# A change to a kernel

A Trainium2 kernel in Tile. Each change is traced through the code before it is run; then its result is given, and at the end why.

## The reference

~~~python
import numpy as np
import jax
import jax.numpy as jnp
def _softmax(x, axis=-1):
    return jax.nn.softmax(x, axis=axis)
def _gelu(x):
    return jax.nn.gelu(x, approximate=True)
def _silu(x):
    return jax.nn.silu(x)
def _sigmoid(x):
    return jax.nn.sigmoid(x)
def _layernorm(x, axis=-1, eps=1e-5):
    m = jnp.mean(x, axis=axis, keepdims=True)
    v = jnp.var(x, axis=axis, keepdims=True)
    return (x - m) / jnp.sqrt(v + eps)
def _scatter_add(tgt, idx, src, axis=0):
    return tgt.at[idx].add(src)
def _segment_sum(src, seg, n):
    return jax.ops.segment_sum(src, seg, n)
kernel_name = 'mk_adj_resnorm_d1_adj_256_13a3ee'
def setup_inputs(seed: int = 0):
    np.random.seed(seed)
    _w = jnp.asarray
    def _rec_inputs():
        import jax
        import jax.numpy as jnp
        _gk = jax.random.key(seed)
        x = 7.22e-05 + 1 * jax.random.normal(jax.random.fold_in(_gk, 1), (8, 4096, 256), jnp.float32)
        _w = (1.0 + jnp.arange(4096, dtype=jnp.float32)) ** -0.5
        _w = _w / _w.mean()
        _pij = jnp.clip(0.00195312 * _w[:, None] * _w[None, :], 0.0, 1.0)
        _a = jax.random.uniform(jax.random.fold_in(_gk, 2), (4096, 4096)) < _pij
        _a = jnp.logical_or(_a, jnp.swapaxes(_a, -1, -2))
        _a = jnp.logical_or(_a, jnp.eye(4096, dtype=bool))
        _af = _a.astype(jnp.float32)
        _af = _af * jax.random.uniform(jax.random.fold_in(_gk, 3), (4096, 4096), jnp.float32, 0.05, 0.119748)
        adj = _af
        return x, adj
    x, adj = _rec_inputs()
    def _L0_gnn_setup():
        import jax, jax.numpy as jnp
        import numpy as np
        B, N, F_IN, F_OUT = (8, 4096, 256, 256)
        key = jax.random.key(seed)
        k1, k2, k3 = jax.random.split(key, 3)
        H = jax.random.normal(k1, (B, N, F_IN), dtype=jnp.float32)
        W = jax.random.normal(k2, (F_IN, F_OUT), dtype=jnp.float32) * (1.0 / np.sqrt(F_IN))
        A = jax.random.normal(k3, (N, N), dtype=jnp.float32) * (1.414 * np.sqrt(2.0 / (N + N)))
        return {'H': H, 'W': W, 'A': A}
    _L0_gnn_all = _L0_gnn_setup()
    _L0_gnn_in = {k: v for k, v in _L0_gnn_all.items() if k in ('W', )}
    del _L0_gnn_all
    return {
        "x": x,
        "adj": adj,
        "L0_gnn_W": _L0_gnn_in["W"],
    }
def reference(x, adj, L0_gnn_W):
    import jax
    import jax.numpy as jnp
    def _L0_gnn_ref(H, W, A):
        import jax, jax.numpy as jnp
        import numpy as np
        B, N, F_IN, F_OUT = (8, 4096, 256, 256)
        HW = jnp.einsum('bnf,fo->bno', H, W)
        A_norm = jax.nn.relu((A + A.T) * 0.5)
        D = jnp.sum(A_norm, axis=1)
        D_safe = jnp.where(D > 0, D, 1.0)
        d_inv_sqrt = jnp.where(D > 0, D_safe ** (-0.5), 0.0)
        DAD = d_inv_sqrt[:, None] * A_norm * d_inv_sqrt[None, :]
        L_norm = jnp.eye(N, dtype=H.dtype) - DAD
        out = jnp.einsum('nm,bmo->bno', L_norm, HW)
        return jax.nn.relu(out)
    x = _layernorm(x + _L0_gnn_ref(x, L0_gnn_W, adj), axis=-1)
    return x
~~~

## The kernel

This version passes the check below.

~~~python
from contextlib import ExitStack, nullcontext
from itertools import chain
import concourse.bass as bass
import concourse.tile as tile
from concourse import mybir
from concourse.masks import make_identity
from concourse._compat import with_exitstack
F32 = mybir.dt.float32
AF = mybir.ActivationFunctionType
ALU = mybir.AluOpType
AX = mybir.AxisListType
BF16 = mybir.dt.bfloat16
I32 = mybir.dt.int32
U32 = mybir.dt.uint32
KINDS = [3, 1, 2, 4, 8, 12, 5, 10, 9, 6, 0]
ONE = slice(1, 5)
OFFERS = [
    (0, (1, 4), (3, 12)),
    (0, (2, 8), (3, 12)),
    (1, (1, 2), (5, 10)),
    (1, (4, 8), (5, 10)),
    (2, (1, 2), (9, 6)),
    (2, (4,), (6,)),
    (2, (8,), (9,)),
]
SEQ = [1, 2, 3, 4, 5, 6, 7, 0, *range(8, 16)]
HUB = {0, 1, 3, 6, *range(8, 15)}
CAPS = [
    [2, 3, 3, 3, 2, 1, 2, 1, 2, 1, 6],
    [1, 3, 3, 3, 2, 1, 1, 1, 2, 1, 4],
    [1, 3, 3, 2, 2, 1, 2, 2, 1, 1, 3],
    [1, 3, 3, 3, 2, 1, 1, 1, 1, 1, 2],
    [1, 3, 3, 2, 2, 2, 1, 1, 1, 1, 2],
    [1, 3, 3, 2, 2, 1, 1, 1, 1, 1, 2],
    [1, 3, 3, 2, 2, 1, 1, 1, 1, 1, 1],
    [1, 3, 3, 2, 2, 1, 1, 1, 1, 0, 2],
    [1, 1, 2, 2, 2, 1, 1, 1, 2, 1, 1],
    [1, 2, 2, 2, 2, 1, 1, 1, 1, 1, 1],
    [1, 2, 2, 2, 2, 1, 1, 1, 1, 1, 1],
    [1, 2, 2, 2, 2, 0, 1, 1, 1, 1, 1],
    [1, 2, 2, 2, 2, 1, 1, 1, 1, 0, 1],
    [1, 2, 2, 2, 2, 1, 1, 1, 1, 0, 1],
    [1, 1, 2, 2, 2, 1, 1, 1, 1, 0, 1],
    [0, 4, 4, 0, 0, 0, 0, 0, 0, 0, 1],
]
@with_exitstack
def kernel_body(
    ctx: ExitStack,
    tc: tile.TileContext,
    x: bass.AP,
    adj: bass.AP,
    w: bass.AP,
    out: bass.AP,
):
    nc = tc.nc
    B, N, F = x.shape
    FO = w.shape[1]
    P = 128
    S = 512
    A = S // P
    NS = N // S
    NB = N // P
    FC = F // P
    G = B * FO
    NU = NB // 2
    Q = 64
    QU = 4
    HOLD = 10
    RING = 12
    EPS = 1e-5
    NK = len(KINDS)
    tiles = [sum(caps) for caps in CAPS]
    first = [[sum(caps[:k]) for k in range(NK)] for caps in CAPS]
    mid = KINDS.index(4), KINDS.index(5)
    tmax = max(tiles)
    const = ctx.enter_context(tc.tile_pool(name="const", bufs=1))
    dram = ctx.enter_context(tc.tile_pool(name="dram", bufs=1, space=bass.MemoryType.DRAM))
    ident = const.tile([P, P], F32, name="ident")
    make_identity(nc, ident)
    w_sb = const.tile([P, FC, FO], F32, name="w_sb")
    nc.scalar.dma_start(w_sb, w.rearrange("(c p) o -> p c o", p=P))
    part = const.tile([P, NB, N // Q], F32, name="part")
    neg_half = const.tile([P, NB], F32, name="neg_half")
    nc.vector.memset(neg_half, -0.5)
    e = const.tile([P, NB], F32, name="e")
    r = const.tile([P, NB], F32, name="r")
    minus_r = const.tile([P, NB], F32, name="minus_r")
    a_dram = dram.tile([N + 1, N], F32, name="a_dram")
    g_dram = dram.tile([N + 1, G], F32, name="g_dram")
    zero = const.tile([NB, P], F32, name="zero")
    nc.vector.memset(zero, 0.0)
    nc.scalar.dma_start(a_dram[N : N + 1, :].rearrange("o (k q) -> (o k) q", q=P), zero)
    nc.scalar.dma_start(g_dram[N : N + 1, :].rearrange("o (k q) -> (o k) q", q=P), zero[: G // P])
    psum = ctx.enter_context(tc.tile_pool(name="psum", bufs=4, space=bass.MemoryType.PSUM))
    ipool = ctx.enter_context(tc.tile_pool(name="ipool", bufs=2))
    lists = {}
    lower = const.tile([P, P], BF16, name="lower")
    ones = const.tile([P, P], BF16, name="ones")
    nc.vector.memset(ones, 1.0)
    nc.gpsimd.affine_select(
        lower, ones, pattern=[[1, P]], compare_op=ALU.is_gt, fill=0.0, base=0, channel_multiplier=-1
    )
    iota_q = const.tile([P, P], F32, name="iota_q")
    nc.gpsimd.iota(
        iota_q, pattern=[[1, P]], base=0, channel_multiplier=0, allow_small_or_imprecise_dtypes=True
    )
    iota_p = const.tile([P, 1], F32, name="iota_p")
    nc.gpsimd.iota(
        iota_p, pattern=[[0, 1]], base=0, channel_multiplier=1, allow_small_or_imprecise_dtypes=True
    )
    jval = const.tile([P, NB], F32, name="jval")
    nc.gpsimd.iota(
        jval, pattern=[[1, NB]], base=-NB, channel_multiplier=0, allow_small_or_imprecise_dtypes=True
    )
    carry = const.tile([P, NK, NB], F32, name="carry")
    nc.vector.memset(carry, 1.0)
    nc.vector.memset(carry[:, :, 0:1], 0.0)
    kinds = const.tile([P, NK], F32, name="kinds")
    limit = const.tile([P, NU, NK], F32, name="limit")
    base = const.tile([P, NU, NK], F32, name="base")
    for k in range(NK):
        nc.gpsimd.memset(kinds[:, k : k + 1], float(KINDS[k] or -1))
        for u in range(NU):
            nc.gpsimd.memset(limit[:, u, k : k + 1], float(CAPS[u][k] * P))
            nc.gpsimd.memset(base[:, u, k : k + 1], float(first[u][k] * P + 1))
    own = const.tile([P, QU, 2], F32, name="own")
    nc.vector.memset(own, 0.0)
    for s in range(QU):
        h = slice((s % 2) * Q, (s % 2 + 1) * Q)
        nc.vector.memset(own[h, s, s // 2 : s // 2 + 1], 1.0)
    over = const.tile([P, NU], F32, name="over")
    def blocks(u):
        return min(2, NB - 1 - 2 * u)
    plan = {}
    def scan(tot, low, n, name):
        incl = ipool.tile([P, n], F32, tag=f"incl{n}", name=f"incl_{name}", bufs=1)
        nc.vector.tensor_tensor_scan(
            incl, carry.rearrange("p k m -> p (k m)")[:, :n], tot, 0.0, ALU.mult, ALU.add
        )
        pos = ipool.tile([P, n], F32, tag=f"pos{n}", name=f"pos_{name}", bufs=1)
        nc.vector.tensor_sub(pos, incl, tot)
        nc.vector.tensor_add(pos, pos, low)
        return pos, incl
    def patterns(u):
        used = ipool.tile([P, QU, NB], F32, tag="used", name=f"used_{u}", bufs=1)
        nb = blocks(u)
        if nb == 1:
            nc.vector.memset(used, 0.0)
        lo = (2 * u + 1) * 2
        nc.vector.tensor_scalar(
            used[:, : 2 * nb],
            part[:, :, lo : lo + 2 * nb].rearrange("p m s -> p s m"),
            0.0,
            None,
            ALU.is_gt,
        )
        diag = used[:, :, 2 * u + 1 : 2 * u + 1 + nb]
        nc.vector.tensor_tensor(diag, diag, own[:, :, :nb], ALU.max)
        two = ipool.tile([P, 2, NB], F32, tag="two", name=f"two_{u}", bufs=1)
        uv = used.rearrange("p (b h) m -> p b h m", b=2)
        nc.vector.scalar_tensor_tensor(two, uv[:, :, 1], 2.0, uv[:, :, 0], ALU.mult, ALU.add)
        pat = ipool.tile([P, NB], F32, tag="pat", name=f"pat_{u}")
        nc.vector.scalar_tensor_tensor(pat, two[:, 1], 4.0, two[:, 0], ALU.mult, ALU.add)
        if u in HUB:
            nc.vector.memset(pat[:, :1], 0.0)
        kind = ipool.tile([P, NK, NB], BF16, tag="kind", name=f"kind_{u}")
        nc.vector.tensor_tensor(
            kind,
            pat.unsqueeze(1).to_broadcast([P, NK, NB]),
            kinds.unsqueeze(2).to_broadcast([P, NK, NB]),
            ALU.is_equal,
        )
        plan[u] = pat, kind
    def count(u, tot, low):
        kind = plan[u][1].rearrange("p k m -> p (k m)")
        nc.tensor.matmul(tot, lhsT=ones, rhs=kind, start=True, stop=True)
        nc.tensor.matmul(low, lhsT=lower, rhs=kind, start=True, stop=True)
    def at_once(*kinds):
        at = [KINDS.index(k) for k in kinds]
        return slice(at[0], at[-1] + 1, at[-1] - at[0] or 1)
    def place(u, tot, low):
        pat, kind = plan[u]
        pos, incl = scan(tot, low, NK * NB, f"k{u}")
        yield
        pos = pos.rearrange("p (k m) -> p k m", k=NK)
        n = ONE.stop - ONE.start
        total = ipool.tile([P, NK], F32, tag="total", name=f"total_{u}", bufs=1)
        nc.vector.tensor_copy(total, incl.rearrange("p (k m) -> p k m", k=NK)[:, :, NB - 1])
        free = ipool.tile([P, NK], F32, tag="free", name=f"free_{u}", bufs=1)
        nc.vector.tensor_tensor(free, total, limit[:, u], ALU.min)
        nc.vector.tensor_add(free, free, base[:, u])
        nc.vector.tensor_tensor(total, total, limit[:, u], ALU.max)
        ends = ipool.tile([P, NK], F32, tag="ends", name=f"ends_{u}", bufs=1)
        nc.vector.tensor_add(ends, base[:, u], limit[:, u])
        upto = ipool.tile([P, 4, n], F32, tag="upto", name=f"upto_{u}", bufs=1)
        nc.vector.tensor_copy(upto[:, 0], limit[:, u, ONE])
        off = ipool.tile([P, 4, n], F32, tag="off", name=f"off_{u}", bufs=1)
        nc.vector.tensor_copy(off[:, 0], base[:, u, ONE])
        for s, ones_, twos in OFFERS:
            k, t = at_once(*ones_), at_once(*twos)
            c = slice(k.start - ONE.start, k.stop - ONE.start, k.step)
            nc.vector.tensor_sub(off[:, s + 1, c], free[:, t], upto[:, s, c])
            nc.vector.tensor_sub(upto[:, s + 1, c], ends[:, t], off[:, s + 1, c])
            nc.vector.tensor_tensor(upto[:, s + 1, c], upto[:, s + 1, c], total[:, k], ALU.min)
            nc.vector.tensor_add(free[:, t], upto[:, s + 1, c], off[:, s + 1, c])
        upper = ipool.tile([P, NK], F32, tag="upper", name=f"upper_{u}", bufs=1)
        nc.vector.tensor_copy(upper, limit[:, u])
        nc.vector.tensor_copy(upper[:, ONE], upto[:, 3])
        fits = ipool.tile([P, NK, NB], F32, tag="fits", name=f"fits_{u}", bufs=1)
        nc.vector.tensor_tensor(
            fits, pos, upper.unsqueeze(2).to_broadcast([P, NK, NB]), ALU.is_lt
        )
        step = ipool.tile([P, 3, n], F32, tag="step", name=f"step_{u}", bufs=1)
        nc.vector.tensor_sub(step, off[:, 1:], off[:, :3])
        way = ipool.tile([P, n, NB], F32, tag="way", name=f"way_{u}", bufs=1)
        for s in range(3):
            more = way if s == 0 else ipool.tile([P, QU, NB], F32, tag="used", name=f"more_{u}_{s}", bufs=1)
            nc.vector.tensor_tensor(
                more, pos[:, ONE], upto[:, s].unsqueeze(2).to_broadcast([P, n, NB]), ALU.is_ge
            )
            nc.vector.tensor_tensor(
                more, more, step[:, s].unsqueeze(2).to_broadcast([P, n, NB]), ALU.mult
            )
            if s > 0:
                nc.vector.tensor_add(way, way, more)
        nc.vector.tensor_add(pos[:, ONE], pos[:, ONE], way)
        nc.vector.tensor_tensor(fits, fits, kind, ALU.mult)
        nc.vector.tensor_tensor(
            pos, pos, base[:, u].unsqueeze(2).to_broadcast([P, NK, NB]), ALU.add
        )
        nc.vector.tensor_tensor(pos, pos, fits, ALU.mult)
        slot = ipool.tile([P, NB], F32, tag="slot", name=f"slot_{u}", bufs=4)
        nc.vector.tensor_reduce(slot, pos.rearrange("p k m -> p m k"), AX.X, ALU.add)
        none = ipool.tile([P, NB], F32, tag="none", name=f"none_{u}", bufs=1)
        nc.vector.tensor_scalar(none, slot, 0.0, None, ALU.is_equal)
        rest = ipool.tile([P, NB], BF16, tag="rest", name=f"rest_{u}", bufs=4)
        nc.vector.scalar_tensor_tensor(rest, pat, 0.0, none, ALU.is_gt, ALU.mult)
        plan[u] = slot, rest
    def count_rest(u, tot, low):
        rest = plan[u][1]
        nc.tensor.matmul(tot, lhsT=ones, rhs=rest, start=True, stop=True)
        nc.tensor.matmul(low, lhsT=lower, rhs=rest, start=True, stop=True)
    def place_rest(u, tot, low):
        slot, rest = plan[u]
        pos, incl = scan(tot, low, NB, f"r{u}")
        yield
        room = CAPS[u][KINDS.index(0)] * P
        nc.vector.tensor_scalar(over[:, u : u + 1], incl[:, NB - 1 : NB], float(room), None, ALU.is_gt)
        fits = ipool.tile([P, NB], F32, tag="fits1", name=f"fits1_{u}", bufs=1)
        nc.vector.scalar_tensor_tensor(fits, pos, float(room), rest, ALU.is_lt, ALU.mult)
        nc.vector.scalar_tensor_tensor(
            pos, pos, float(first[u][KINDS.index(0)] * P + 1), fits, ALU.add, ALU.mult
        )
        nc.vector.tensor_add(slot, slot, pos)
        ip = ipool.tile([P, NB], I32, tag="ip", name=f"ip_{u}", bufs=1)
        nc.vector.tensor_scalar(ip, slot, -1.0, None, ALU.add)
        digit = ipool.tile([P, NB], I32, tag="digit", name=f"digit_{u}", bufs=1)
        at = ipool.tile([P, 2, NB], F32, tag="at", name=f"at_{u}", bufs=4)
        nc.vector.tensor_single_scalar(digit, ip, 7, ALU.arith_shift_right)
        nc.vector.tensor_copy(at[:, 0], digit)
        nc.vector.tensor_single_scalar(digit, ip, P - 1, ALU.bitwise_and)
        nc.vector.tensor_copy(at[:, 1], digit)
        plan[u] = at
    def spread(u, hot, inn, val):
        at, t = plan[u], tiles[u]
        plan[u] = hot, val
        for m in range(0, NB, NB // 4):
            ms = slice(m, m + NB // 4)
            nc.vector.tensor_tensor(
                hot[:, ms],
                iota_q.unsqueeze(1).to_broadcast([P, NB // 4, P]),
                at[:, 1, ms].unsqueeze(2).to_broadcast([P, NB // 4, P]),
                ALU.is_equal,
            )
            yield
        nc.vector.tensor_tensor(
            inn[:, :, :t],
            iota_q[:, :t].unsqueeze(1).to_broadcast([P, NB, t]),
            at[:, 0, :].unsqueeze(2).to_broadcast([P, NB, t]),
            ALU.is_equal,
        )
        nc.vector.tensor_tensor(
            val[:, :, 0, :t], inn[:, :, :t], jval.unsqueeze(2).to_broadcast([P, NB, t]), ALU.mult
        )
        nc.vector.tensor_scalar(val[:, :, 1, :t], inn[:, :, :t], iota_p, None, ALU.mult)
    def collect(u, pl):
        hot, val = plan[u]
        for m in range(NB):
            nc.tensor.matmul(
                pl,
                lhsT=hot[:, m, :],
                rhs=val[:, m, :, : tiles[u]],
                start=(m == 0),
                stop=(m == NB - 1),
            )
    def index(u, pl):
        t = tiles[u]
        low = ipool.tile([P, tmax], F32, tag="low", name=f"low_{u}")
        nc.vector.tensor_copy(low[:, :t], pl[:, 1, :])
        nc.vector.scalar_tensor_tensor(low[:, :t], pl[:, 0, :], float(P), low[:, :t], ALU.mult, ALU.add)
        gi = ipool.tile([P, tmax], U32, tag="gi", name=f"gi_{u}", bufs=3)
        nc.vector.tensor_scalar(gi[:, :t], low[:, :t], float(N), None, ALU.add)
        ai = ipool.tile([P, tmax], U32, tag="ai", name=f"ai_{u}", bufs=3)
        m0, m1 = first[u][mid[0]], first[u][mid[1]]
        if blocks(u) == 1:
            m0 = m1 = t
        for ts, n, k in (
            (slice(0, m0), NB, 2 * u + 1),
            (slice(m0, m1), NB, 2 * u + 2),
            (slice(m1, t), NU, u),
        ):
            if ts.start == ts.stop:
                continue
            nc.vector.tensor_scalar(
                ai[:, ts], low[:, ts], float(n), float(N * n + k), ALU.mult, ALU.add
            )
        plan[u] = gi, ai
        yield
    def run(steps):
        for _ in steps:
            pass
    blocks_pool = ctx.enter_context(tc.tile_pool(name="adj", bufs=4))
    with (
        tc.tile_pool(name="sym", bufs=3) as spool,
        tc.tile_pool(name="xin", bufs=2) as xpool,
        tc.tile_pool(name="stat1", bufs=2) as stat1,
        ExitStack() as holds,
    ):
        hpool = {
            m: holds.enter_context(tc.tile_pool(name=f"hold_{m}", bufs=1)) for m in range(NB - HOLD, NB)
        }
        strips = holds.enter_context(tc.tile_pool(name="strips", bufs=10))
        def load_adj(i, j):
            t = blocks_pool.tile([P, A, S], F32, tag="adj", name=f"adj_{i}_{j}")
            nc.sync.dma_start(
                t,
                adj[i * S : (i + 1) * S, j * S : (j + 1) * S].rearrange("(a p) s -> p a s", p=P),
            )
            return t
        def symmetrise(i, j, tij, tji, sym):
            for a in range(A):
                pt = psum.tile([P, S], F32, tag="b0", name=f"tr_{i}_{j}_{a}")
                for c in range(A):
                    ins = nc.tensor.transpose(
                        pt[:, c * P : (c + 1) * P], tji[:, c, a * P : (a + 1) * P], ident
                    )
                done_pe.append(ins.ins)
                nc.vector.tensor_add(sym[:, a, :], pt, tij[:, a, :])
                yield
        def keep(i, j, sym, diag):
            nc.scalar.activation(sym, sym, AF.Relu, scale=0.5)
            nc.vector.tensor_reduce(
                part[:, i * A : (i + 1) * A, j * S // Q : (j + 1) * S // Q],
                sym.rearrange("p a (c q) -> p a c q", q=Q),
                AX.X,
                ALU.add,
            )
            nc.scalar.dma_start(
                a_dram[i * S : (i + 1) * S, j * S : (j + 1) * S].rearrange("(a p) s -> p a s", p=P), sym
            )
            if i == j:
                for a in range(A):
                    nc.gpsimd.tensor_copy(diag[:, a, :], sym[:, a, a * P : (a + 1) * P])
        def degrees(i):
            ms = slice(i * A, (i + 1) * A)
            deg = stat1.tile([P, A], F32, tag="deg", name=f"deg_{i}")
            none = stat1.tile([P, A], F32, tag="none", name=f"none_{i}")
            nc.vector.tensor_reduce(deg, part[:, ms, :], AX.X, ALU.add)
            nc.vector.tensor_scalar(none, deg, 0.0, None, ALU.is_le)
            nc.vector.tensor_add(e[:, ms], deg, none)
            nc.gpsimd.tensor_tensor(r[:, ms], e[:, ms], neg_half[:, :A], ALU.pow)
            nc.vector.tensor_scalar(minus_r[:, ms], r[:, ms], -1.0, None, ALU.mult)
        def lower_diagonal(i, diag):
            ms = slice(i * A, (i + 1) * A)
            minus_e = stat1.tile([P, A], F32, tag="minus_e", name=f"minus_e_{i}")
            nc.vector.tensor_scalar(minus_e, e[:, ms], -1.0, None, ALU.mult)
            for a in range(A):
                m = i * A + a
                nc.vector.scalar_tensor_tensor(
                    diag[:, a, :], ident, minus_e[:, a : a + 1], diag[:, a, :], ALU.mult, ALU.add
                )
                nc.gpsimd.dma_start(
                    a_dram[m * P : (m + 1) * P, m * P : (m + 1) * P], diag[:, a, :]
                )
        held = {}
        lead = [psum.tile([P, S], F32, tag="b1", name=f"lead_{c}") for c in range(G // S)]
        done = []
        done_pe = []
        waiting = []
        loads = []
        def load(t, source):
            with tc.issue_after(loads[-1]) if loads else nullcontext():
                loads.append(nc.gpsimd.dma_start(t, source).ins)
        def fetch(m):
            t = strips.tile([P, P], F32, tag="strip", name=f"strip_{m}")
            load(t, a_dram[m * P : (m + 1) * P, :P])
            return t
        def multiply(m, g, strip):
            for c in range(G // S):
                nc.tensor.matmul(
                    lead[c],
                    lhsT=strip,
                    rhs=g[:, c * S : (c + 1) * S],
                    start=not done,
                    stop=len(done) == NB - 1,
                    skip_group_check=True,
                )
                yield
            done.append(m)
        def form(m, known, alone=False):
            H = B // 2
            xin = []
            for h in range(2):
                t = xpool.tile([P, H, F], F32, tag="xin", name=f"xin_{m}_{h}", bufs=3)
                source = x[h * H : (h + 1) * H, m * P : (m + 1) * P, :].rearrange("b p f -> p b f")
                if alone:
                    load(t, source)
                else:
                    nc.sync.dma_start(t, source)
                xin.append(t)
            xt = xpool.tile([P, B, FC, P], F32, tag="xt", name=f"xt_{m}", bufs=1)
            for b in range(0, B, 2):
                pt = psum.tile([P, 2, FC, P], F32, tag="b0", name=f"xtr_{m}_{b}")
                for k in range(2):
                    for c in range(FC):
                        nc.tensor.transpose(pt[:, k, c, :], xin[b // H][:, b % H + k, c * P : (c + 1) * P], ident)
                nc.scalar.copy(xt[:, b : b + 2], pt)
                yield
            if known:
                g = xpool.tile([P, G], F32, tag="g", name=f"gt_{m}")
            else:
                g = hpool[m].tile([P, G], F32, name=f"held_{m}")
            for b in range(0, B, 2):
                pg = psum.tile([P, 2 * FO], F32, tag="b0", name=f"pg_{m}_{b}")
                for k in range(2):
                    for c in range(FC):
                        ins = nc.tensor.matmul(
                            pg[:, k * FO : (k + 1) * FO],
                            lhsT=xt[:, b + k, c, :],
                            rhs=w_sb[:, c, :],
                            start=(c == 0),
                            stop=(c == FC - 1),
                        )
                done_pe.append(ins.ins)
                to = g[:, b * FO : (b + 2) * FO]
                if known:
                    nc.scalar.mul(to, pg, r[:, m : m + 1])
                else:
                    nc.scalar.copy(to, pg)
                yield
            if known:
                nc.scalar.dma_start(g_dram[m * P : (m + 1) * P, :], g)
                waiting.append((m, g, fetch(m)))
            else:
                held[m] = g
        def release(m):
            g = held.pop(m)
            if m % 2:
                nc.vector.tensor_scalar(g, g, r[:, m : m + 1], None, ALU.mult)
            else:
                nc.scalar.mul(g, g, r[:, m : m + 1])
            nc.scalar.dma_start(g_dram[m * P : (m + 1) * P, :], g)
            waiting.append((m, g, fetch(m)))
        diags = {}
        def release_all(i):
            for m in range(i * A, (i + 1) * A):
                if m in held:
                    release(m)
            lower_diagonal(i, diags.pop(i))
        known, early = [], list(range(NB - HOLD, NB))
        credit = 0.0
        due = []
        def run_due(flush=False):
            for d in due:
                d[0] -= 1
            while due and (flush or due[0][0] <= 0):
                _, fn, args = due.pop(0)
                fn(*args)
        def count_place(u):
            tot = psum.tile([P, NK * NB], F32, tag="b0", name=f"tot_{u}")
            low = psum.tile([P, NK * NB], F32, tag="b0", name=f"low_{u}")
            count(u, tot, low)
            run(place(u, tot, low))
        def count_place_rest(u):
            pr = psum.tile([P, 2, NB], F32, tag="b0", name=f"pr_{u}")
            count_rest(u, pr[:, 0], pr[:, 1])
            run(place_rest(u, pr[:, 0], pr[:, 1]))
        def collect_index(u):
            pl = psum.tile([P, 2, tiles[u]], F32, tag="b0", name=f"pl_{u}")
            collect(u, pl)
            run(index(u, pl))
        def spread_early(u):
            hot = spool.tile([P, A, S], F32, tag="sym", name=f"hot_{u}")
            mixed = blocks_pool.tile([P, A, S], F32, tag="adj", name=f"mixed_{u}")
            mixed = mixed.rearrange("p a s -> p (a s)")
            n = NB * tmax
            return spread(
                u,
                hot.rearrange("p a s -> p (a s)").bitcast(BF16).rearrange("p (m q) -> p m q", q=P),
                mixed[:, :n].rearrange("p (m t) -> p m t", t=tmax),
                mixed[:, n : 2 * n].bitcast(BF16).rearrange("p (m k t) -> p m k t", k=2, t=tmax),
            )
        for i in range(NS):
            diag = stat1.tile([P, A, P], F32, tag="diag", name=f"diag_{i}")
            for j in range(i, NS):
                tij = load_adj(i, j)
                tji = load_adj(j, i) if j > i else tij
                parts = [(i, j, tij, tji)] + ([(j, i, tji, tij)] if j > i else [])
                parts = [(p, spool.tile([P, A, S], F32, tag="sym", name=f"sym_{p[0]}_{p[1]}")) for p in parts]
                credit += (1.0 if j > i else 0.5) * (1 if i < 4 else 2)
                beside = [multiply(*args) for args in waiting]
                waiting.clear()
                products = len(beside)
                some = i < NS - 2 or i == j
                while some and credit >= 1.0 and (known or early):
                    beside.append(form(known.pop(0), True, i >= 4) if known else form(early.pop(0), False))
                    credit -= 1.0
                    some = i < NS - 2
                credit = min(credit, 1.0)
                for p, sym in parts:
                    for _ in symmetrise(*p, sym):
                        pass
                if i == NS - 1:
                    release_all(i - 1)
                    beside = beside[products:] + beside[:products]
                for n, b in enumerate(beside):
                    with tc.issue_after(done_pe[-1]) if i == NS - 1 and n < 2 else nullcontext():
                        for _ in b:
                            pass
                for (rows, cols, _, _), sym in parts:
                    keep(rows, cols, sym, diag)
                run_due()
            degrees(i)
            diags[i] = diag
            if i != NS - 2:
                release_all(i)
            known += range(i * A, min((i + 1) * A, NB - HOLD))
            if i == 1:
                for n, u in enumerate(SEQ[:2]):
                    patterns(u)
                    due += [[2 + n, count_place, (u,)], [4 + n, count_place_rest, (u,)]]
                due.sort(key=lambda d: d[0])
            elif i == 2:
                for n, u in enumerate(SEQ[2:4]):
                    patterns(u)
                    due.append([1 + n, count_place, (u,)])
                due.append([3, count_place_rest, (SEQ[2],)])
            elif i < 5 and i > 2:
                pieces = spread_early(SEQ[i - 3])
                for n in range(5):
                    due.append([1 + n // 2, next, (pieces, None)])
                due.append([4, collect_index, (SEQ[i - 3],)])
        run_due(True)
        for m in known:
            for _ in form(m, True):
                pass
        for args in sorted(waiting, key=lambda args: args[0] >= NB - HOLD):
            for _ in multiply(*args):
                pass
    def residual(i, engine):
        xr = blocks_pool.tile([P, B, F], F32, tag="adj", name=f"xr_{i}")
        engine.dma_start(xr, x[:, i * P : (i + 1) * P, :].rearrange("b p f -> p b f"))
        return xr
    def evict(i, py, ypool):
        y = ypool.tile([P, B, FO], F32, tag="y", name=f"y_{i}", bufs=1)
        for c in range(G // S):
            nc.scalar.activation(
                y.rearrange("p b o -> p (b o)")[:, c * S : (c + 1) * S],
                py[c],
                AF.Relu,
                scale=minus_r[:, i : i + 1],
            )
        return y
    def moments(i, y, z, stat):
        nc.vector.tensor_add(z, z, y)
        return statistics(i, z, stat)
    def statistics(i, z, stat, tag=""):
        n = z.shape[1]
        stats = stat.tile([P, n, 6], F32, tag=f"stats{n}", name=f"stats_{i}{tag}")
        mv = stat.tile([P, n, 2], F32, tag=f"mv{n}", name=f"mv_{i}{tag}")
        rstd = stat.tile([P, n], F32, tag=f"rstd{n}", name=f"rstd_{i}{tag}")
        for b in range(n):
            nc.vector.bn_stats(stats[:, b, :], z[:, b, :])
        for b in range(n):
            nc.vector.bn_aggr(mv[:, b, :], stats[:, b, :])
        nc.vector.tensor_scalar(rstd, mv[:, :, 1], EPS, None, ALU.add)
        return mv, rstd
    def inverse_root(i, v, stat):
        n = v.shape[1]
        half = stat.tile([P, n], F32, tag="half", name=f"half_{i}")
        bits = stat.tile([P, n], I32, tag="bits", name=f"bits_{i}")
        root = stat.tile([P, n], F32, tag="root", name=f"root_{i}")
        nc.vector.tensor_single_scalar(bits, v.bitcast(I32), 1, ALU.arith_shift_right)
        nc.vector.tensor_copy(half, bits)
        nc.vector.tensor_scalar(root.bitcast(I32), half, -1.0, float(0x5F3759DF), ALU.mult, ALU.add)
        for _ in range(3):
            nc.vector.tensor_mul(half, root, root)
            nc.vector.scalar_tensor_tensor(half, half, -0.5, v, ALU.mult, ALU.mult)
            nc.vector.scalar_tensor_tensor(root, half, 1.5, root, ALU.add, ALU.mult)
        return root
    def normalise(i, z, mv, rstd):
        for b in range(B):
            nc.vector.tensor_scalar(
                z[:, b, :],
                z[:, b, :],
                mv[:, b, 0:1],
                rstd[:, b : b + 1],
                ALU.subtract,
                ALU.mult,
            )
        nc.sync.dma_start(out[:, i * P : (i + 1) * P, :].rearrange("b p f -> p b f"), z)
    a_rows = a_dram.rearrange("j (c q) -> (j c) q", q=P)
    a_pairs = a_dram.rearrange("j (c q) -> (j c) q", q=2 * P)
    def targets(u, kind):
        if kind == 0:
            kind = 15 if blocks(u) == 2 else 3
        out = []
        for b in range(2):
            h = kind >> 2 * b & 3
            if h:
                out.append((b, {1: slice(0, Q), 2: slice(Q, P), 3: slice(0, P)}[h]))
        return out
    def steps_of(u):
        of = {k: list(range(f, f + c)) for k, f, c in zip(KINDS, first[u], CAPS[u])}
        groups = []
        for one, two in ((1, 2), (0, None), (3, None), (6, None), (9, None), (5, 10), (12, None), (4, 8)):
            a, b = of[one], of.get(two, [])
            groups.append(
                [[(k, ts[n]) for k, ts in ((one, a), (two, b)) if n < len(ts)] for n in range(max(len(a), len(b)))]
            )
        few, all_rows = groups[:2]
        all_rows += [[(0, -1)]] * (u in HUB)
        if len(all_rows) < 4:
            return few + all_rows + list(chain.from_iterable(groups[2:]))
        mixed = [s for n in range(max(len(few), len(all_rows))) for s in few[n : n + 1] + all_rows[n : n + 1]]
        return mixed + list(chain.from_iterable(groups[2:]))
    with (
        tc.tile_pool(name="ypool", bufs=2) as ypool,
        tc.tile_pool(name="rows", bufs=RING + 2) as apool,
        ExitStack() as gath,
    ):
        ring = [
            gath.enter_context(tc.tile_pool(name=f"gath_{k}", bufs=1)).tile([P, G], F32, name=f"g{k}")
            for k in range(RING)
        ]
        hub = gath.enter_context(tc.tile_pool(name="hub", bufs=1)).tile([P, G], F32, name="g_hub")
        hub_loads = []
        ring_tiles = []
        lpool = gath.enter_context(tc.tile_pool(name="spread", bufs=1))
        stat = gath.enter_context(tc.tile_pool(name="stat", bufs=3))
        steps = [(u, step) for u in SEQ for step in steps_of(u)]
        order = [(u, k, t) for u, step in steps for k, t in step]
        got = {}
        engines = {
            "pe": mybir.EngineType.PE,
            "act": mybir.EngineType.Activation,
            "dve": mybir.EngineType.DVE,
            "pool": mybir.EngineType.Pool,
        }
        def queue(engine):
            traced = reversed(nc.cur_bb.bb.instructions)
            return tc.issue_after(next(i for i in traced if i.engine == engines[engine]))
        def gather(n):
            if n >= len(order):
                return
            u, kind, t = order[n]
            both = len(targets(u, kind)) == 2
            at = apool.tile([P, 2 * P], F32, tag="a", name=f"ga_{u}_{t % tmax}")
            if t < 0:
                if not hub_loads:
                    with queue("pool"):
                        hub_loads.append(nc.gpsimd.dma_start(hub, g_dram[:P, :]))
                with queue("pool"):
                    nc.gpsimd.dma_start(at, a_dram[:P, (2 * u + 1) * P : (2 * u + 3) * P])
                got[u, t] = (at, hub)
                return
            gi, ai = plan[u]
            with queue("pool"):
                nc.gpsimd.indirect_dma_start(
                    out=at if both else at[:, :P],
                    out_offset=None,
                    in_=a_pairs if both else a_rows,
                    in_offset=bass.IndirectOffsetOnAxis(ap=ai[:, t : t + 1], axis=0),
                    element_offset=P if both else 0,
                )
            n = len(ring_tiles)
            gt = ring[n % RING]
            ring_tiles.append(gt)
            with queue("pool"):
                nc.gpsimd.indirect_dma_start(
                    out=gt,
                    out_offset=None,
                    in_=g_dram,
                    in_offset=bass.IndirectOffsetOnAxis(ap=gi[:, t : t + 1], axis=0),
                    bounds_check=N if n < RING else N - 1,
                    oob_is_err=False,
                )
            got[u, t] = (at, gt)
        later = []
        def after(n, fn, *args):
            later.append((n, fn, args))
        def run_later(by):
            ready = [l for l in later if l[0] <= by]
            later[:] = [(n - by, fn, args) for n, fn, args in later if n > by]
            for _, fn, args in ready:
                fn(*args)
        u = SEQ[0]
        xr = {i: residual(i, nc.sync) for i in (0, *range(2 * u + 1, 2 * u + 1 + blocks(u)))}
        for n in range(RING):
            gather(n)
        n = RING
        py = {0: lead}
        left = {}
        def finish_last(i):
            z, banks = xr.pop(i), py.pop(i)
            y = ypool.tile([P, B, FO], F32, tag="y", name=f"y_{i}", bufs=1)
            n = S // FO
            parts = [slice(c * n, (c + 1) * n) for c in range(G // S)]
            for c, bs in enumerate(parts):
                with queue("act"):
                    nc.scalar.activation(
                        y[:, bs].rearrange("p b o -> p (b o)"),
                        banks[c],
                        AF.Relu,
                        scale=minus_r[:, i : i + 1],
                    )
            with queue("pool"):
                nc.gpsimd.tensor_add(z[:, parts[0]], z[:, parts[0]], y[:, parts[0]])
            with queue("dve"):
                nc.vector.tensor_add(z[:, parts[1]], z[:, parts[1]], y[:, parts[1]])
            stats = []
            for c in range(len(parts) + 1):
                if c < len(parts):
                    if c == 2:
                        with queue("dve"):
                            nc.vector.tensor_add(z[:, parts[3]], z[:, parts[3]], y[:, parts[3]])
                    with queue("dve"):
                        mv, rstd = statistics(i, z[:, parts[c]], stat, f"_{c}")
                    if c == 0:
                        with queue("pool"):
                            nc.gpsimd.tensor_add(z[:, parts[2]], z[:, parts[2]], y[:, parts[2]])
                    with queue("pool"):
                        nc.gpsimd.tensor_tensor(rstd, rstd, neg_half[:, :n], ALU.pow)
                    stats.append((mv, rstd))
                if c == 0:
                    continue
                bs, (mv, rstd) = parts[c - 1], stats[c - 1]
                shift = stat.tile([P, n], F32, tag="shift", name=f"shift_{c - 1}")
                with queue("dve"):
                    nc.vector.scalar_tensor_tensor(shift, mv[:, :, 0], -1.0, rstd, ALU.mult, ALU.mult)
                for b in range(n):
                    nc.scalar.activation(
                        y[:, bs.start + b, :],
                        z[:, bs.start + b, :],
                        AF.Identity,
                        bias=shift[:, b : b + 1],
                        scale=rstd[:, b : b + 1],
                    )
                nc.sync.dma_start(out[bs, i * P : (i + 1) * P, :].rearrange("b p f -> p b f"), y[:, bs])
        def finish(i):
            if i == NB - 1:
                finish_last(i)
                return
            with queue("act"):
                y = evict(i, py.pop(i), ypool)
            def rest():
                z = xr.pop(i)
                with queue("dve"):
                    mv, var = moments(i, y, z, stat)
                with queue("dve"):
                    rstd = inverse_root(i, var, stat)
                def end():
                    in_turn(normalise, i, z, mv, rstd)
                after(3, end)
            after(1, rest)
        def residuals(rows):
            for i in rows:
                with queue("act"):
                    xr[i] = residual(i, nc.scalar)
        ahead = {u: {k: SEQ[n + k] for k in (2, 3, 4) if n + k < NU} for n, u in enumerate(SEQ)}
        def prepare(u):
            if 2 in ahead[u]:
                v = ahead[u][2]
                in_turn(
                    run,
                    spread(
                        v,
                        lpool.tile([P, NB, P], BF16, tag="hot", name=f"hot_{v}", bufs=1),
                        lpool.tile([P, NB, tmax], F32, tag="inn", name=f"inn_{v}", bufs=1),
                        lpool.tile([P, NB, 2, tmax], BF16, tag="val", name=f"val_{v}", bufs=1),
                    ),
                )
            if 4 in ahead[u]:
                in_turn(patterns, ahead[u][4])
        def lists(u):
            one = psum.tile([P, S], F32, tag="b0", name=f"lists0_{u}")
            two = psum.tile([P, S], F32, tag="b0", name=f"lists1_{u}")
            w = NK * NB
            tot, low = one[:, :w], two[:, :w]
            pr = one[:, w : w + 2 * NB].rearrange("p (k m) -> p k m", k=2)
            reads = []
            with queue("pe"):
                if 4 in ahead[u]:
                    count(ahead[u][4], tot, low)
                if 3 in ahead[u]:
                    count_rest(ahead[u][3], pr[:, 0], pr[:, 1])
                if 2 in ahead[u]:
                    v = ahead[u][2]
                    pl = two[:, w : w + 2 * tiles[v]].rearrange("p (k t) -> p k t", k=2)
                    collect(v, pl)
                    reads.append(index(v, pl))
            if 3 in ahead[u]:
                reads.append(place_rest(ahead[u][3], pr[:, 0], pr[:, 1]))
            if 4 in ahead[u]:
                reads.append(place(ahead[u][4], tot, low))
            def read(last):
                for steps in reads:
                    in_turn(next, steps, None)
                if last:
                    for steps in reads:
                        in_turn(run, steps)
            after(1, read, False)
            after(6, read, True)
        def in_turn(fn, *args):
            with queue("dve"):
                fn(*args)
        finish(0)
        side = None
        for q, (u, step) in enumerate(steps):
            new = q == 0 or steps[q - 1][0] != u
            last = q + 1 == len(steps) or steps[q + 1][0] != u
            if new:
                after(6, prepare, u)
                if q > 0:
                    after(10 if u != SEQ[-1] else 4, residuals, range(2 * u + 1, 2 * u + 1 + blocks(u)))
                left = {}
                for v, st in steps[q:]:
                    if v == u:
                        for k, t in st:
                            for b, _ in targets(u, k):
                                left[b] = left.get(b, 0) + 1
                begun = set()
                for b in range(blocks(u)):
                    py[2 * u + 1 + b] = []
            work = [(b, rows, *got[u, t]) for m in range(2) for k, t in step for b, rows in targets(u, k)[m : m + 1]]
            if work[0][1] == side != slice(0, P):
                work.reverse()
            side = work[-1][1]
            for b in sorted({wk[0] for wk in work}):
                if not py[2 * u + 1 + b]:
                    py[2 * u + 1 + b] = [
                        psum.tile([P, S], F32, tag=f"b{b}", name=f"py_{u}_{b}_{c}") for c in range(G // S)
                    ]
            fresh = []
            for b, rows, at, gt in work:
                hs = {(b, h) for h in range(2) if rows.start <= h * Q < rows.stop}
                assert not hs & begun or hs <= begun
                fresh.append(not hs & begun)
                begun |= hs
                left[b] -= 1
            for c in range(G // S):
                for (b, rows, at, gt), new_rows in zip(work, fresh):
                    both = any(len(targets(u, k)) == 2 for k, t in step)
                    off = b * P if both else 0
                    n_rows = rows.stop - rows.start
                    by = P // 4 if n_rows == Q and u >= 8 else n_rows
                    for lo in range(rows.start, rows.stop, by):
                        with queue("pe"):
                            nc.tensor.matmul(
                                py[2 * u + 1 + b][c][lo : lo + by, :],
                                lhsT=at[:, off + lo : off + lo + by],
                                rhs=gt[:, c * S : (c + 1) * S],
                                start=new_rows,
                                stop=left[b] == 0,
                                skip_group_check=True,
                            )
            for k, t in step:
                gather(n)
                n += 1
            run_later(sum(1 + (rows == slice(0, P)) for _, rows, _, _ in work))
            for b in {wk[0] for wk in work}:
                if left[b] == 0:
                    finish(2 * u + 1 + b)
                    if b == 0:
                        after(2, lists, u)
        while later:
            run_later(1)
    anyf = ipool.tile([P, 1], F32, tag="anyf", name="anyf")
    nc.vector.tensor_reduce(anyf, over, AX.X, ALU.max)
    anyi = ipool.tile([P, 1], I32, tag="anyi", name="anyi")
    nc.vector.tensor_copy(anyi, anyf)
    short = nc.values_load(anyi[0:1, 0:1], min_val=0, max_val=1)
    with tc.If(short > 0):
        with (
            tc.tile_pool(name="full", bufs=3) as full,
            tc.tile_pool(name="ypool3", bufs=2) as ypool,
            tc.tile_pool(name="stat3", bufs=3) as stat,
        ):
            for i in range(NB):
                lt = full.tile([P, NB, P], F32, tag="l", name=f"l_{i}", bufs=2)
                nc.sync.dma_start(
                    lt, a_dram[:N, i * P : (i + 1) * P].rearrange("(m p) q -> p m q", p=P)
                )
                py = [psum.tile([P, S], F32, tag="b0", name=f"pz_{i}_{c}") for c in range(G // S)]
                for m in range(NB):
                    gt = full.tile([P, G], F32, tag="g", name=f"gf_{i}_{m}", bufs=4)
                    nc.sync.dma_start(gt, g_dram[m * P : (m + 1) * P, :])
                    for c in range(G // S):
                        nc.tensor.matmul(
                            py[c],
                            lhsT=lt[:, m, :],
                            rhs=gt[:, c * S : (c + 1) * S],
                            start=(m == 0),
                            stop=(m == NB - 1),
                        )
                y = evict(i, py, ypool)
                z = residual(i, nc.scalar)
                mv, var = moments(i, y, z, stat)
                normalise(i, z, mv, inverse_root(i, var, stat))
_INS = ["x", "adj", "L0_gnn_W"]
_OUTS = [((8, 4096, 256), "float32")]
def kernel(**inputs):
    import numpy as _np
    import concourse.bacc as _bacc
    import concourse.tile as _tile
    from concourse import mybir as _mybir
    from concourse.bass_utils import run_bass_kernel_spmd as _run
    nc = _bacc.Bacc("TRN2", target_bir_lowering=False, num_devices=1)
    arrays, args = {}, []
    for name in _INS:
        a = _np.ascontiguousarray(inputs[name])
        arrays[f"in_{name}_dram"] = a
        args.append(nc.dram_tensor(f"in_{name}_dram", a.shape, _mybir.dt.from_np(a.dtype), kind="ExternalInput").ap())
    for i, (shape, dtype) in enumerate(_OUTS):
        dt = _mybir.dt.from_np(_np.dtype(dtype))
        args.append(nc.dram_tensor(f"out_{i}_dram", shape, dt, kind="ExternalOutput").ap())
    with _tile.TileContext(nc) as tc:
        kernel_body(tc, *args)
    r = _run(nc, [arrays], core_ids=[0])
    got = tuple(r.results[0][f"out_{i}_dram"] for i in range(len(_OUTS)))
    return got[0]
~~~

## The check

Each version is built for the chip and then run in the instruction-level simulator with its race detector on. The run must end, and the outputs must be finite and agree with the reference within bounds. A version can fail by a data race, a semaphore race, a deadlock, NaN or inf, wrong values, a read of memory that it has not written, or a refusal by the build. The simulator fills memory that was never written with NaN and refuses most reads of bytes that still belong to an earlier tile. Tile gives a tile its slot at its first write; tiles of one tag take their slots in the order in which the code first writes them, while other ready work may be reordered; a deadlock over slots is found when the kernel is built.

## Change 1, to the kernel above

~~~diff
--- before.py
+++ after.py
@@ -67,6 +67,7 @@
     QU = 4
     HOLD = 10
     RING = 12
+    KP = 2
     EPS = 1e-5
     NK = len(KINDS)
     tiles = [sum(caps) for caps in CAPS]
@@ -655,7 +656,7 @@
             "pe": mybir.EngineType.PE,
             "act": mybir.EngineType.Activation,
             "dve": mybir.EngineType.DVE,
-            "pool": mybir.EngineType.Pool,
+            "pool": mybir.EngineType.Pool, "sp": mybir.EngineType.SP,
         }
         def queue(engine):
             traced = reversed(nc.cur_bb.bb.instructions)
@@ -825,6 +826,13 @@
             with queue("dve"):
                 fn(*args)
         finish(0)
+        ticks = []
+        def follow(after_, before_):
+            tc.add_manual_dep(
+                after_.ins, before_.ins.name,
+                mybir.DependencyInfo(mybir.DependencyClass.Sync, mybir.DependencyReason.DATA),
+                reason="one bank, two row tiles",
+            )
         side = None
         for q, (u, step) in enumerate(steps):
             new = q == 0 or steps[q - 1][0] != u
@@ -858,22 +866,33 @@
                 fresh.append(not hs & begun)
                 begun |= hs
                 left[b] -= 1
+            few = all(rows.stop - rows.start < P for _, rows, _, _ in work)
+            nk = KP if few else 1
             for c in range(G // S):
-                for (b, rows, at, gt), new_rows in zip(work, fresh):
-                    both = any(len(targets(u, k)) == 2 for k, t in step)
-                    off = b * P if both else 0
-                    n_rows = rows.stop - rows.start
-                    by = P // 4 if n_rows == Q and u >= 8 else n_rows
-                    for lo in range(rows.start, rows.stop, by):
+                first_of_step = True
+                for kp in range(nk):
+                    cc = (c + kp * (G // S) // nk) % (G // S)
+                    ps = slice(kp * P // nk, (kp + 1) * P // nk)
+                    for (b, rows, at, gt), new_rows in zip(work, fresh):
+                        both = any(len(targets(u, k)) == 2 for k, t in step)
+                        off = b * P if both else 0
                         with queue("pe"):
-                            nc.tensor.matmul(
-                                py[2 * u + 1 + b][c][lo : lo + by, :],
-                                lhsT=at[:, off + lo : off + lo + by],
-                                rhs=gt[:, c * S : (c + 1) * S],
-                                start=new_rows,
-                                stop=left[b] == 0,
+                            ins = nc.tensor.matmul(
+                                py[2 * u + 1 + b][cc][rows, :],
+                                lhsT=at[ps, off + rows.start : off + rows.stop],
+                                rhs=gt[ps, cc * S : (cc + 1) * S],
+                                start=new_rows and c < (G // S) // nk,
+                                stop=left[b] == 0 and c >= (nk - 1) * (G // S) // nk,
                                 skip_group_check=True,
                             )
+                        if nk > 1:
+                            if first_of_step and len(ticks) > 1:
+                                follow(ins, ticks[-2])
+                            first_of_step = False
+                if nk > 1:
+                    with queue("sp"):
+                        ticks.append(nc.sync.nop())
+                    follow(ticks[-1], ins)
             for k, t in step:
                 gather(n)
                 n += 1
~~~

### Trace

1. The hunks, in order.
- `KP = 2`: a new constant, the number of contraction halves.
- `engines` gains `"sp"`, so `queue("sp")` can be used.
- `ticks` and `follow`: a list of SP nops and a helper that adds a Sync/DATA edge by hand.
- Matmul loop: the 32-column split `by` is removed. Steps whose rows are all 64 wide split K into partitions 0:64 and 64:128 of `at` and `gt`, with bank `cc` rotated, new `start`/`stop`, and one SP nop per `c`. It touches PSUM tags `b0` and `b1`, tiles `py[...][cc]`, and new PE/SP semaphore edges.

2. Shapes. G = 2048 and S = 512, so there are 4 banks per block, each tile `[128, 512]` fp32. A few step has `lhsT` `[64, 64]`, `rhs` `[64, 512]` and output `[64, 512]`. Both operands use the same `ps`, starting at 0 or 64. The output starts at 0 or 64. The Trainium skill, "TensorE: Matmul & The Clock Gate", requires the tile position to match these start partitions, at 0/32/64/96. These values are legal. With `by` gone, every half-row output is one 64-partition write over the same two quadrants as before.

3. Which steps are few? `targets` gives: kind 1 is (0, 0:64), kind 2 is (0, 64:128), 4 and 8 the same on block 1. Kinds 5, 10, 9 and 6 give two half targets each. Kinds 3, 12 and 0 are full rows. The groups in `steps_of` never mix full and half kinds in one step. Few steps are therefore (1,2), (6), (9), (5,10) and (4,8); the others have nk = 1, where cc = c and `ps` is 0:128.

4. Bank rotation at nk = 2, cc = (c + 2·kp) % 4:
- c=0: kp0 to bank 0, kp1 to bank 2.
- c=1: kp0 to bank 1, kp1 to bank 3.
- c=2: kp0 to bank 2, kp1 to bank 0.
- c=3: kp0 to bank 3, kp1 to bank 1.
Every bank receives both K halves exactly once, so the sum is complete.

5. Flags. The expression `(G // S) // nk` is 2, so `start` holds for c = 0, 1, which is the first visit to each bank. `(nk - 1) * 4 // nk` is 2, so `stop` holds for c = 2, 3, the second visit. At nk = 1 the tests are c < 4 and c >= 0, the old flags. Could a start clear the bits of the other half? Rows 0:64 are quadrants 0-1 and rows 64:128 are quadrants 2-3, and the zero region covers only the written quadrants. Could two entries of `work` hit the same (b, half) in one step? Pair (5,10) gives (0,lo), (0,hi), (1,lo), (1,hi), all distinct. The values are right if the order holds.

6. The hazard: each bank × quadrant is now written from two row tiles. The Trainium skill, "PSUM — Partial Sum Buffer", states that different row tiles must not access one bank at the same time and that software has to synchronise them. Program order of matmuls alone does not settle it, since distinct row tiles run concurrently. Inside one `c`, kp0 and kp1 go to banks two apart within a block, and blocks 0 and 1 use separate tags, so nothing is shared there. Adjacent `c` use disjoint banks: {0,2} against {1,3}.

7. Same bank, within a step: c and c+2. A nop is appended after each `c` and `follow(ticks[-1], ins)` makes it wait for the last matmul of that `c`. At c=2, `ticks` ends in t0, t1, so `ticks[-2]` is t0. The first matmul of c=2 waits for t0, which waited for completion of the last matmul of c=0. At c=3, `ticks[-2]` is t1. The tensor engine page states that matmuls start and end in program order, so the last one covers the earlier ones and the later ones of c=2 start behind the first. The warning about a nop as completion signal concerns a trailing nop on the producing engine. Here the increment sits on the matmul and the SP nop waits for it, so that warning is met.

8. Same bank, between two few steps. At c=0 of the next step `ticks[-2]` is the previous few step's t2, covering banks 0 and 2. At c=1 the list ends in t3, t0', so `ticks[-2]` is t3, covering banks 1 and 3. In the very first few step (u = 1, step 0) `len(ticks) > 1` is false for c = 0, 1, where no half tile has yet written those tiles. From c=2 on it is always true. The chain is complete for few-to-few.

9. Same bank, few step next to a full step. This has no manual edge. For u = 1, `CAPS[1]` has 3 of kinds 1 and 2 and 4 of kind 0, plus the hub, so `all_rows` has 5 entries and the order is `mixed`: few, full, few, full.
- Few to full: c=3 ends with row tile 64 writing bank 1 and, before it, row tile 0 writing bank 3. The full step then writes block 0 bank 0 first, last written at c=2 by row tile 64, with no semaphore between.
- Full to few: the full step ends on bank 3; the few step's c=0 waits only for an older tick.
Is this two row tiles in one bank at once? The full matmul uses rows 0:128, which overlaps both halves. The measured collision in the PSUM page is between different row tiles of one tiling mode, and a K=128 matmul is not a row tile disjoint from either half; it needs the same sub-arrays. Whether a 64-row tile and a full-array matmul can overlap in one bank, the Trainium skill does not say outright. The concurrency it describes is for differing row groups, which is not the case here, so this is a risk and not a certain fault.

10. Other PE work into reused slots. `lists` tiles take tag `b0` slots only after `evict` on ACT releases them, a semaphore chain behind the last matmul. `evict` reads are tracked on the same `py` tiles as before.

11. Deadlock through SP? The SP queue also carries the `normalise` stores and `finish_last` stores. `queue("sp")` puts each nop behind the last traced SP instruction. A store waits on work that was traced earlier than the store, and every new edge points to an instruction traced earlier. The stores carry no edge behind nops, and the scheduler emits one order that respects all edges, so each queue follows it. Does a store placed before a nop wait on a later matmul? It waits only on producers earlier in that same order. No cycle forms, and slot demand is unchanged.

12. The build. `queue("sp")` finds an SP instruction, as `residual(i, nc.sync)` was traced just before. `follow` matches the documented `add_manual_dep` form, with Sync in place of NoSync. The builder's handling of `nc.sync.nop()` and its return value is not printed. No SBUF or PSUM space is added.

13. Weighing. Values and flags close in steps 4 and 5, and no deadlock appears in step 11. The riskiest new access is the second row tile's write into a bank, closed by `follow(ins, ticks[-2])` together with `follow(ticks[-1], ins)`. The few-to-full boundary of step 9 remains a possible bank conflict, and a refusal over the nop is a lesser chance; neither is certain. The forecast is a pass, with a data race as the next most likely result.

Verdict before the run: it passes the check (chance of passing: 56 in 100).

### Result

The version passed the check. It also gave the right result on a Trainium2 chip.

## Why change 1 passed

A near version failed with a data race:

~~~text
PsumBankConflict: PSUM bank conflict (core 0): PE WRITE(py_1_0_2_5260) and the earlier PE WRITE(py_1_0_2_5260) both use PSUM bank 5, partitions 0-31, and nothing orders them: the earlier instruction is PE instruction #2335 and engine PE is only synchronized with PE instructions through #2300. PSUM collision: two Tensor Engine matmuls from different row tiles (stationary operands at SBUF partitions 64 and 0, tiling mode 64x64) write the same PSUM bank quadrant (partitions 0-63 and 0-63) without ordering. The PE array runs different row tiles of one tiling mode concurrently; on trn2 this is NRT error 1004 (PSUM_COLLISION) at 4 or more fp32 columns per matmul and silently wrong sums at 1-2 colu [cut]
~~~

From that version to this one:

~~~diff
--- before.py
+++ after.py
@@ -657,5 +657,5 @@
             "act": mybir.EngineType.Activation,
             "dve": mybir.EngineType.DVE,
-            "pool": mybir.EngineType.Pool,
+            "pool": mybir.EngineType.Pool, "sp": mybir.EngineType.SP,
         }
         def queue(engine):
@@ -827,4 +827,11 @@
                 fn(*args)
         finish(0)
+        ticks = []
+        def follow(after_, before_):
+            tc.add_manual_dep(
+                after_.ins, before_.ins.name,
+                mybir.DependencyInfo(mybir.DependencyClass.Sync, mybir.DependencyReason.DATA),
+                reason="one bank, two row tiles",
+            )
         side = None
         for q, (u, step) in enumerate(steps):
@@ -863,4 +870,5 @@
             nk = KP if few else 1
             for c in range(G // S):
+                first_of_step = True
                 for kp in range(nk):
                     cc = (c + kp * (G // S) // nk) % (G // S)
@@ -870,5 +878,5 @@
                         off = b * P if both else 0
                         with queue("pe"):
-                            nc.tensor.matmul(
+                            ins = nc.tensor.matmul(
                                 py[2 * u + 1 + b][cc][rows, :],
                                 lhsT=at[ps, off + rows.start : off + rows.stop],
@@ -878,4 +886,12 @@
                                 skip_group_check=True,
                             )
+                        if nk > 1:
+                            if first_of_step and len(ticks) > 1:
+                                follow(ins, ticks[-2])
+                            first_of_step = False
+                if nk > 1:
+                    with queue("sp"):
+                        ticks.append(nc.sync.nop())
+                    follow(ticks[-1], ins)
             for k, t in step:
                 gather(n)
~~~

The split into contraction halves makes each `py` tile receive writes from two row tiles, `ps` 0:64 and 64:128. The Trainium skill, "PSUM — Partial Sum Buffer", states the rule: different row tiles must not use one bank at once, and software must order them. The message agrees and limits it to one tiling mode. The kernel before the change was safe because every matmul there contracted over all 128 partitions.

With cc = (c + 2·kp) % 4, trips 0 and 2 share tiles 0 and 2 with the halves swapped, and trips 1 and 3 share tiles 1 and 3. `follow(ticks[-1], ins)` makes an SP nop wait for the last matmul of a trip. `follow(ins, ticks[-2])` makes the first matmul two trips later wait for that nop, also across few steps. Program order of matmuls covers the others in both trips.

The near version lacks these edges. Its message names `py_1_0_2`, partitions 0-63, stationary operands at 64 and 0. The pair is likely c=0, kp=1 (partition 64) and c=2, kp=0 (partition 0) in the first step of u = 1, kind 1. That is the pair the first nop orders here.

A half-tile step beside a full step has no manual edge. The detector raised nothing there, and the chip run was right.

The trace in hindsight. Steps 6 to 8 decided it: they named the two-row-tile rule and ran `ticks[-2]` within a step and between few steps.

Step 9 left the few-to-full boundary open, resting on a guess about shared row groups. The message confines the collision to row tiles of one tiling mode, the detector passed that boundary, and the chip run gave the right result; no run isolates that boundary. Step 12 rested on unprinted handling of `nc.sync.nop()`, which the build accepted. Step 11 assumed one schedule respecting all edges; no deadlock arose.

To carry over. When a change splits a matmul's contraction into row tiles that accumulate into the same PSUM tile, list which trips write each bank and quadrant from which row tile. Check that every such pair within one tiling mode has between the two a wait on the completion of the earlier matmul, or of a later matmul that covers it, or an explicit drain, since queue order on TensorE alone does not separate them.
